# A change to a kernel

A Trainium2 kernel in Tile. Each change is traced through the code before it is run; then its result is given, and at the end why.

## The inputs

From the reference program:

~~~python
kernel_name = 'mk_seq_preln_d2_jaxref_r4_2d83eb'
~~~

The reference program's inputs, by name, type and shape:

~~~text
L0_attn_x: float32 [2, 1024, 512]
L0_attn_Wq: float32 [16, 512, 32]
L0_attn_bq: float32 [16, 32]
L0_attn_Wk: float32 [16, 512, 32]
L0_attn_bk: float32 [16, 32]
L0_attn_Wv: float32 [16, 512, 32]
L0_attn_bv: float32 [16, 32]
L0_attn_Wo: float32 [512, 512]
L0_attn_bo: float32 [512]
L0_ffn_gate_w: float32 [32, 512]
L0_ffn_w_gate_proj: float32 [32, 192, 512]
L0_ffn_w_up_proj: float32 [32, 192, 512]
L0_ffn_w_down_proj: float32 [32, 512, 192]
L1_attn_w_in: float32 [2048, 512]
L1_attn_w_param: float32 [2064, 512]
L1_attn_w_out: float32 [512, 1024]
L1_ffn_lut: float32 [16]
L1_ffn_gate_idx: int32 [1376, 512]
L1_ffn_up_idx: int32 [1376, 512]
L1_ffn_down_idx: int32 [512, 1376]
~~~

## The kernel

This version passes the check below. Parts that the changes do not touch are left out, as marked.

~~~python
from contextlib import ExitStack
from itertools import chain, islice
import concourse.bass as bass
import concourse.tile as tile
from concourse import mybir
from concourse._compat import with_exitstack
F32 = mybir.dt.float32
I32 = mybir.dt.int32
U32 = mybir.dt.uint32
BF16 = mybir.dt.bfloat16
AF = mybir.ActivationFunctionType
ALU = mybir.AluOpType
AX = mybir.AxisListType
PSUM = bass.MemoryType.PSUM
DRAM = bass.MemoryType.DRAM
P = 128
B, T, D = 2, 1024, 512
NT = B * T
NBLK = NT // P
NCC = D // P
LN_EPS = 1e-5
F32_MIN = -3.4028234663852886e38
H, DH = 16, 32
NG = H // 4
TBLK = T // P
E, I, TOPK = 32, 192, 8
NPAIR = E // 2
NHC = 2 * I // P
TT = 512
NTT = NT // TT
CAPB = 5
CAP = CAPB * P
FRONTB = 2
BACK = CAP - FRONTB * P
ROW = D + 1 + E
SH, SD, CT = 16, 64, 8
NHP = SH // 2
NCH = 8
ST = 128
NST = T // ST
NSEQ = ST // 64
SCH = ST // CT
FI, NLUT = 1376, 16
NFC = (FI + P - 1) // P
FTAIL = FI - (NFC - 1) * P
def _moments(nc, g, x_sb, blk, mv):
    stats = g["small"].tile([P, 6], F32, tag="ln_st", name="ln_st")
    nc.vector.bn_stats(stats, x_sb[:, blk, :])
    nc.vector.bn_aggr(mv, stats)
def _norms(nc, g, x_sb, blocks):
    n = len(blocks)
    mv = g["small"].tile([P, n, 2], F32, tag="ln_mv", name="ln_mv")
    for i, blk in enumerate(blocks):
        _moments(nc, g, x_sb, blk, mv[:, i, :])
    rstd = g["small"].tile([P, n], F32, tag="ln_rs", name="ln_rs")
    nc.scalar.activation(rstd, mv[:, :, 1], AF.Sqrt, bias=g["eps"])
    return mv, rstd
def _normed(nc, x_sb, i, blk, norms, pool, row):
    mv, rstd = norms
    xn = pool.tile([P, row[1]], F32, tag=row[0], name="ln_xn")[:, :D]
    nc.vector.tensor_scalar(
        xn, x_sb[:, blk, :], mv[:, i, 0:1], rstd[:, i : i + 1], ALU.subtract, ALU.mult
    )
    return xn
def _turn(nc, g, xn, blk, xnT, psum, tag):
    pt = psum.tile([P, NCC, P], F32, tag=tag, name="ln_pt")
    for cc in range(NCC):
        nc.tensor.transpose(pt[:, cc, :], xn[:, cc * P : (cc + 1) * P], g["ident"])
    nc.scalar.copy(xnT[:, :, blk * P : (blk + 1) * P], pt)
def _layer_norm(nc, g, x_sb, blocks, xnT, pool, psum, tag):
    norms = _norms(nc, g, x_sb, blocks)
    nc.vector.reciprocal(norms[1], norms[1])
    for i, blk in enumerate(blocks):
        xn = _normed(nc, x_sb, i, blk, norms, pool, ("ln_xn", D))
        _turn(nc, g, xn, blk, xnT, psum, tag)
class _Router:
    def __init__(self, tc, g, x_sb, a, pool, rows, acc, left, ready):
# ... lines 78 to 81 left out
        self.earlier = self.mask = None
        self.over = pool.tile([P, 1], I32, tag="over", name="over")
        self.wr = pool.tile([P, NCC, E], F32, tag="wr", name="wr")
        nc.scalar.dma_start(out=self.wr, in_=a["wr"])
        self.ones = pool.tile([P, P], F32, tag="ones", name="ones")
        nc.gpsimd.memset(self.ones, 1.0)
        self.before = pool.tile([P, P], F32, tag="before", name="before")
# ... lines 89 to 92 left out
        self.number = pool.tile([P, NBLK], I32, tag="number", name="number")
        nc.gpsimd.iota(self.number, pattern=[[P, NBLK]], base=0, channel_multiplier=1)
        self.spare = pool.tile([P, NBLK, TOPK], I32, tag="spare", name="spare")
# ... lines 96 to 99 left out
        self.first = pool.tile([P, E], I32, tag="first", name="first")
        nc.gpsimd.iota(self.first, pattern=[[CAP, E]], base=1, channel_multiplier=0)
        self.last = pool.tile([P, E], I32, tag="last", name="last")
        nc.gpsimd.iota(self.last, pattern=[[CAP, E]], base=CAP, channel_multiplier=0)
        self.room = pool.tile([P, E], F32, tag="room", name="room")
    def count(self, more):
        s = self.pool.tile([P, E], F32, tag="earlier", name="earlier", bufs=3)
        if self.earlier is None:
            self.tc.nc.vector.tensor_copy(s, more)
        else:
            self.tc.nc.vector.tensor_tensor(s, self.earlier, more, ALU.add)
        self.earlier = s
    def total(self, bank):
        total = bank("p", [P, E])
        self.tc.nc.tensor.matmul(total, lhsT=self.ones, rhs=self.earlier, start=True, stop=True)
        return total
    def second(self, bank):
        nc = self.tc.nc
        nc.vector.tensor_scalar(
            self.room, self.total(bank), -1.0, float(CAP), ALU.mult, ALU.add
        )
        nc.vector.tensor_scalar(self.room, self.room, float(BACK), None, ALU.min)
        self.earlier = None
    def route(self, blocks, wk, row_of, bank, apart=False):
# ... lines 124 to 128 left out
        mv = g["small"].tile([P, n, 2], F32, tag="ln_mv", name="ln_mv")
# ... lines 130 to 137 left out
        rstd = g["small"].tile([P, n], F32, tag="ln_rs", name="ln_rs")
# ... lines 139 to 142 left out
        logits = wk.tile([P, n, E], F32, tag="logits", name="logits")
# ... lines 144 to 153 left out
        for row in xr:
# ... lines 155 to 157 left out
            xT.append(wk.tile([P, NCC, P], F32, tag="rt_xT", name="rt_xT", bufs=n))
# ... lines 159 to 168 left out
        top = wk.tile([P, n, TOPK], F32, tag="top", name="top")
        left = wk.tile([P, n, E], F32, tag="left", name="left")
# ... lines 171 to 176 left out
        chosen = wk.tile([P, n, E], F32, tag="chosen", name="chosen")
# ... lines 178 to 190 left out
        valid = wk.tile([P, n, E], F32, tag="valid", name="valid")
        key = wk.tile([P, n, E], F32, tag="key", name="key")
        def each(t):
            return t.unsqueeze(1).to_broadcast([P, n, E])
# ... lines 195 to 202 left out
        slot = wk.tile([P, n, TOPK], F32, tag="slot", name="slot")
        for i in range(n):
            nc.vector.max(slot[:, i, :], key[:, i, :])
        idx = self.pool.tile([P, n, TOPK], U32, tag="idx", name="idx", bufs=3)
        none = wk.tile([P, n, TOPK], F32, tag="none", name="none")
# ... lines 208 to 211 left out
        ex = wk.tile([P, n, E], F32, tag="ex", name="ex")
# ... lines 213 to 218 left out
        den = wk.tile([P, n], F32, tag="den", name="den")
# ... lines 220 to 227 left out
        miss = wk.tile([P, n, E], F32, tag="miss", name="miss")
# ... lines 229 to 253 left out
    def finish(self, bank):
        nc = self.tc.nc
        more = self.pool.tile([P, E], F32, tag="more", name="more")
        nc.vector.tensor_tensor(more, self.total(bank), self.room, ALU.subtract)
        most = self.pool.tile([P, 1], F32, tag="most", name="most")
        nc.vector.tensor_reduce(most, more, AX.X, ALU.max)
        nc.vector.tensor_scalar(self.over, most, 0.0, None, ALU.is_gt)
def _after(tc, later, earlier, kind=mybir.DependencyClass.Sync):
    tc.add_manual_dep(
        later.ins, earlier.ins.name, mybir.DependencyInfo(kind, mybir.DependencyReason.DATA)
    )
def _attention(tc, g, x_sb, a, router, gates, load_gates, make_experts):
    nc = tc.nc
    rows, acc, ready = router.rows, router.acc, router.ready
    with ExitStack() as ctx:
        wp = ctx.enter_context(tc.tile_pool(name="at_w", bufs=1, side="right"))
        ps_f = ctx.enter_context(tc.tile_pool(name="at_ps_f", bufs=2, space=PSUM))
        dr = ctx.enter_context(tc.tile_pool(name="at_dr", bufs=2, space=DRAM))
        inner = ctx.enter_context(ExitStack())
        kv = inner.enter_context(tc.tile_pool(name="at_kv", bufs=1))
        wk = inner.enter_context(tc.tile_pool(name="at_wk", bufs=2))
        pp = inner.enter_context(tc.tile_pool(name="at_p", bufs=1))
        rp = inner.enter_context(tc.tile_pool(name="at_row", bufs=4))
        ps_s = inner.enter_context(tc.tile_pool(name="at_ps_s", bufs=4, space=PSUM))
        ps_y = inner.enter_context(tc.tile_pool(name="at_ps_y", bufs=2, space=PSUM))
        def load_x(blocks):
            for blk in blocks:
                nc.sync.dma_start(
                    out=x_sb[:, blk, :], in_=a["x"][blk * P : (blk + 1) * P, :]
                )
        w = {}
        def load_w(n, tag):
            w[n] = wp.tile([P, NCC, D], F32, tag=tag, name=n)
            nc.sync.dma_start(out=w[n], in_=a[n])
        def load_qk(n):
            w[n] = (
                gates.tile([P, NCC, 2 * I], F32, tag="wgu", name=n, bufs=2),
                wp.tile([P, NCC, P], F32, tag=n, name=n),
            )
            for t, c in zip(w[n], (0, 2 * I)):
                nc.sync.dma_start(out=t, in_=a[n][:, :, c : c + t.shape[2]])
# ... lines 295 to 300 left out
        cmask = wp.tile([P, P], F32, tag="cmask", name="cmask")
        nc.scalar.dma_start(out=cmask, in_=a["consts"][:, 3, :])
        bqk = wp.tile([P, 2, NG], F32, tag="bqk", name="bqk")
        nc.scalar.dma_start(out=bqk, in_=a["bqk"])
        bqs = wp.tile([P, NG], F32, tag="bqs", name="bqs")
        bvo = wp.tile([P, 2, D], F32, tag="bvo", name="bvo")
        for i in range(2):
            nc.scalar.dma_start(out=bvo[:, i, :], in_=a["bvo"][i].partition_broadcast(P))
        blank = rp.tile([P, ROW], F32, tag="row", name="blank")
        nc.gpsimd.memset(blank, 0.0)
        nob = wp.tile([P, 1], I32, tag="nob", name="nob")
        nc.gpsimd.iota(nob, pattern=[[0, 1]], base=NT, channel_multiplier=1)
        nc.gpsimd.tensor_copy(blank[:, D : D + 1], nob)
        def clear():
            for n in range(E * CAPB):
                yield rows[1 + n * P : 1 + (n + 1) * P, :], blank
            for n in range(NBLK + 1):
                yield acc[1][n * P : (n + 1) * P, :], blank[:, :D]
            yield acc[0][NT : NT + P, :], blank[:, :D]
        clearing = clear()
        def clear_some(n, after):
            for dst, src in islice(clearing, n):
                t = nc.sync.dma_start(out=dst, in_=src)
                _after(tc, t, after)
                if src is blank:
                    ready.append(t)
        qa = [kv.tile([P, 2, T], F32, tag=f"qa{i}", name=f"qa{i}") for i in range(2)]
        ka = [kv.tile([P, 2, T], F32, tag=f"ka{i}", name=f"ka{i}") for i in range(2)]
        nm = kv.tile([P, 4, P], F32, tag="nm", name="nm")
        xnT = kv.tile([P, NCC, T], F32, tag="xnT", name="xnT")
        v = kv.tile([P, TBLK, H // 2, 3, DH], F32, tag="v", name="v")
# ... lines 332 to 354 left out
        def output_bias(b):
            for blk in range(b * TBLK, (b + 1) * TBLK):
                tc.keep_in_program_order(
                    nc.gpsimd.tensor_tensor(
                        x_sb[:, blk, :], x_sb[:, blk, :], bvo[:, 1, :], ALU.add
                    )
                )
                yield
        def project_v(b):
            for sb in range(TBLK):
                pv = ps_f.tile([P, D], F32, tag="f", name="pv")
# ... lines 366 to 380 left out
        def project_qk(i):
# ... lines 382 to 385 left out
            for hf in range(2):
                tok = slice(hf * 512, (hf + 1) * 512)
                for s, (dst, wn) in enumerate(((q, "wq"), (k, "wk"))):
                    pq = ps_f.tile([P, 512], F32, tag="f", name="pq")
# ... lines 390 to 428 left out
        def maxima(i, psum, tag):
            q, k = qa[i % 2], ka[i % 2]
            mx = mxs[i] = g["small"].tile(
# ... lines 432 to 435 left out
            for unit in units:
                sp = [psum.tile([P, 512], F32, tag=tag, name="sp") for _ in range(2)]
# ... lines 438 to 452 left out
                for hh in range(2):
                    for (tb, pr, k0, k1), (c0, c1) in zip(unit, at):
                        m = mx[:, tb, pr, hh]
                        if k1 == tb + 1:
                            c1 -= P
                            junk = wk.tile([P, P], F32, tag="junk", name="junk", bufs=1)
# ... lines 459 to 469 left out
        def fold(i, hf):
# ... lines 471 to 478 left out
            pt = ps_s.tile([P, 4, P], F32, tag="s", name="nm_ps")
# ... lines 480 to 490 left out
        def finish(i, qt, y):
            gi = i % NG
            sums = dr.tile([4, 512], F32, tag="sums", name="sums")
            inv = dr.tile([4, 512], F32, tag="inv", name="inv")
            raw = wk.tile([P, 2, 512], F32, tag="raw", name="raw", bufs=1)
# ... lines 496 to 500 left out
            sm = g["small"].tile([P, 16], F32, tag="sm", name="sm", bufs=2)
# ... lines 502 to 505 left out
            rb = wk.tile([P, 2, 512], F32, tag="rb", name="rb", bufs=1)
# ... lines 507 to 518 left out
        def scores(i, qt, kb):
# ... lines 520 to 522 left out
            for j in range(4):
                half = slice((j % 2) * 64, (j % 2) * 64 + 64)
                st = ps_s.tile([P, 512], F32, tag="s", name="st")
# ... lines 526 to 534 left out
                if n < TBLK:
                    pT = router.pool.tile([P, ROW], F32, tag=f"row{n}", name="pT")[:, :512]
                else:
                    pT = pp.tile([P, 512], F32, tag=f"p{n}", name="pT")
# ... lines 539 to 565 left out
        def project_out(b, y):
            for tb in range(TBLK):
                po = ps_f.tile([P, D], F32, tag="f", name="po")
                for cc in range(NCC):
                    nc.tensor.matmul(
                        po, lhsT=y[:, cc, tb * P : (tb + 1) * P], rhs=w["wo"][:, cc, :],
                        start=cc == 0, stop=cc == NCC - 1,
                    )
                blk = b * TBLK + tb
                nc.vector.tensor_tensor(x_sb[:, blk, :], x_sb[:, blk, :], po, ALU.add)
                yield
        def run(steps):
            for _ in steps:
                pass
        def route_first():
            ready, sent = [], []
            def bank(tag, shape):
                return ps_f.tile(shape, F32, tag="f", name="rt_" + tag)
            def row_of(blk):
                return rp.tile([P, ROW], F32, tag="row", name="row")
            def routing():
                for blk in range(0, TBLK, 2):
                    while blk > 2 * len(sent) + 2:
                        yield
                    routed = yield from router.route([blk, blk + 1], wk, row_of, bank)
                    ready.append(router.send(routed, range(TOPK)))
                    yield
            def sending():
                for _ in range(TBLK // 2):
                    while not ready:
                        yield
                    yield from ready.pop(0)
                    sent.append(True)
            return routing(), sending()
        def route_last(y):
            experts = make_experts()
            psum = ctx.enter_context(tc.tile_pool(name="rt_ps", bufs=1, space=PSUM))
            router.mask = None
            experts.banks = {"g": (psum, "g", 3), "t": (psum, "t", 2), "o": (ps_f, "f", 2)}
            def bank(tag, shape):
                if tag == "t":
                    return psum.tile(shape, F32, tag="t", name="rt_t", bufs=2)
                return psum.tile(shape, F32, tag="p", name="rt_" + tag)
            def row_of(blk):
                return router.pool.tile(
                    [P, ROW], F32, tag=f"row{blk % TBLK}", name="row"
                )
# ... lines 613 to 616 left out
            for i, blocks in enumerate(parts):
                sk = ctx.enter_context(tc.tile_pool(name=f"rt_wk{i}", bufs=1))
                routes.append(router.route(blocks, sk, row_of, bank, apart=True))
            routed = {}
            def go(r, n=1):
                for _ in range(n):
                    done = advance(routes[r])
                    if done:
                        routed[r] = done[0]
                        run(router.send(routed[r], range(places[r])))
# ... lines 627 to 646 left out
        def advance(routing):
            try:
                next(routing)
            except StopIteration as end:
                return [end.value] if end.value else []
            return []
        def first_groups():
            run(normalise(0))
            nc.vector.tensor_scalar(bqs, bqk[:, 0, :], DH**-0.5, None, ALU.mult)
            run(project_qk(0))
            other = chain(project_v(0), project_qk(1))
            for u, _ in enumerate(maxima(0, ps_s, "s")):
                if u % 3:
                    next(other)
            run(fold(0, 0))
            run(fold(0, 1))
            load_w("wo", "wvo")
        def group(i, beside, sending):
            b, gi = divmod(i, NG)
            if gi == 0:
                yT[0] = wp.tile([P, NG, T], F32, tag="yT", name="yT")
# ... lines 668 to 672 left out
            def one(n):
                nonlocal y
                qt, kb = blocks[n]
                if kb == 0:
                    y = [ps_y.tile([P, 512], F32, tag="y", name="y") for _ in range(2)]
                values(i, qt, kb, made[n], y)
# ... lines 679 to 751 left out
def _look_up(tc, g, a, pool, lut, ffn_w):
    nc = tc.nc
    half = FI // 2
    pieces = []
    for src, dst in (("gidx", "wg"), ("uidx", "wu")):
        for cc in range(NCC):
            for hf in range(2):
                cols = slice(hf * half, (hf + 1) * half)
                pieces.append((P, half, a[src][:, cc, cols], ffn_w[dst][:, cc, cols]))
    for fc in range(NFC - 1):
        pieces.append((P, D, a["didx"][:, fc, :], ffn_w["wd"][:, fc, :]))
    pieces.append((FTAIL, D, a["didx_tail"], ffn_w["wd_tail"]))
    def load(n, width, src, dst):
        idx = pool.tile([P, half], I32, tag="idx", name="idx", bufs=2)[:n, :width]
        nc.sync.dma_start(out=idx, in_=src)
        return idx
    def shorten(idx, n, width, src, dst):
        short = pool.tile([P, half], BF16, tag="short", name="short", bufs=2)[:n, :width]
        nc.scalar.copy(short, idx)
        return short
    idx = load(*pieces[0])
    yield
    short = shorten(idx, *pieces[0])
    for i, (n, width, src, dst) in enumerate(pieces):
        more = pieces[i + 1 : i + 2]
        acc = pool.tile([P, half], F32, tag="acc", name="acc", bufs=2)[:n, :width]
        for k in range(NLUT):
# ... lines 779 to 782 left out
            else:
                hit = pool.tile([P, half], BF16, tag="hit", name="hit", bufs=2)[:n, :width]
# ... lines 785 to 797 left out
def _expert_gates(tc, a, loaded):
    nc = tc.nc
    HB = P // 2
    def load(e, pool, bufs):
        wgu = pool.tile([P, NCC, 2 * I], F32, tag="wgu", name="wgu", bufs=bufs)
        m, t = ((0, P), (HB, 0))[e % 2]
        for s, n in enumerate(("wg", "wu")):
            src = a[n][e // 2]
# ... lines 806 to 809 left out
            nc.sync.dma_start(
                out=wgu[:, :, 2 * P + s * HB : 2 * P + (s + 1) * HB],
                in_=src[:, :, c + t : c + t + HB],
            )
        loaded[e] = wgu
    return load
class _Experts:
    def __init__(self, tc, g, a, router, pools, gates, load_gates, loaded):
# ... lines 818 to 821 left out
        self.banks = {}
        order = [(0, 0), (1, 0), (2, 0), (0, 1), (1, 1)]
        for n in range(3, E):
            order += [(n, 0), (n - 1, 1)]
        self.order = order + [(E - 1, 1)]
        self.xg, self.wds, self.turned, self.made = {}, {}, {}, {}
        self.turn = 0
        self.both = False
    def bank(self, kind, shape, name):
        pool, tag, bufs = self.banks[kind]
        return pool.tile(shape, F32, tag=tag, name=name, bufs=bufs)
    def expert(self, p):
        return E - 1 - self.order[p][0]
    def blocks(self, p):
        return (FRONTB, CAPB - FRONTB)[self.order[p][1]]
    def load_rows(self, p):
        if p >= len(self.order):
            return
        tc, e, n = self.tc, self.expert(p), self.blocks(p)
        back = self.order[p][1]
        xg = self.wk.tile([P, CAPB - FRONTB, ROW], F32, tag="xg", name="xg", bufs=3)[:, :n]
        needed = [
            s for sent in self.router.sent[: 1 + back] for s in chain(*sent[: E - e])
        ]
        r = 1 + e * CAP + back * FRONTB * P
        got = tc.nc.sync.dma_start(
            out=xg,
            in_=self.router.rows[r : r + n * P, :].rearrange("(n p) d -> p n d", p=P),
        )
        for s in needed:
            _after(tc, got, s)
        tc.declare_no_dep(
            got.ins, group="sent", keep=[s.ins for s in needed],
            reason="the others bring no row of this part",
        )
        tc.add_to_no_dep_group("read", got.ins)
        self.xg[p] = xg
    def load_weights(self, n):
# ... lines 860 to 864 left out
        HB = P // 2
        nc = self.tc.nc
        wd = self.wds[n] = self.dw.tile([P, 2, D], F32, tag="wd", name="wd", bufs=4)
        src = self.a["wd"][e // 2]
        nc.sync.dma_start(out=wd[:, 0, :], in_=src[:, e % 2 * 2, :])
        tail = src[e % 2 * HB : (e % 2 + 1) * HB, 1, :]
        for r in (0, HB):
            nc.sync.dma_start(out=wd[r : r + HB, 1, :], in_=tail)
    def begin_turn(self, p):
        if p >= len(self.order):
            return
        nc, n, xg = self.tc.nc, self.blocks(p), self.xg[p]
        most = CAPB - FRONTB
        xgT = self.wk.tile([P, NCC, most * P], F32, tag="xgT", name="xgT", bufs=2)
        tok = self.wk.tile([P, most], U32, tag="tok", name="tok", bufs=4)[:, :n]
        rw = self.wk.tile([P, most], F32, tag="rw", name="rw", bufs=4)[:, :n]
        nc.vector.tensor_copy(rw, xg[:, :, D + 1 + self.expert(p)])
        nc.vector.tensor_copy(tok, xg[:, :, D])
        self.turned[p] = xgT, tok, rw
    def turn_block(self, p, j):
        if p >= len(self.order) or j >= self.blocks(p):
            return
        nc, xg, xgT = self.tc.nc, self.xg[p], self.turned[p][0]
        pt = self.bank("t", [P, NCC, P], "xg_ps")
        for cc in range(NCC):
            nc.tensor.transpose(pt[:, cc, :], xg[:, j, cc * P : (cc + 1) * P], self.g["ident"])
        nc.scalar.copy(xgT[:, :, j * P : (j + 1) * P], pt)
    def gates(self, p, m):
        nc = self.tc.nc
        HB = P // 2
        cols = self.blocks(p) * P
        xgT, wgu = self.turned[p][0], self.loaded[self.expert(p)]
        pg = self.bank("g", [P, (CAPB - FRONTB) * P], "pg")[:, :cols]
        for cc in range(NCC):
            nc.tensor.matmul(
                pg, lhsT=wgu[:, cc, m * P : (m + 1) * P], rhs=xgT[:, cc, :cols],
                start=cc == 0, stop=cc == NCC - 1,
            )
        most = (CAPB - FRONTB) * P
        if m == 0:
            hT = self.wk.tile([P, most], F32, tag="hT", name="hT", bufs=2)
            hU = self.wk.tile([P, FRONTB * P], F32, tag="hU", name="hU", bufs=2)
            s = self.wk.tile([P, most], F32, tag="s", name="s", bufs=3)
            self.made[p] = hT, hU, s
            nc.scalar.activation(s[:, :cols], pg, AF.Silu)
        elif m == 1:
            hT, hU, s = self.made[p]
            nc.vector.tensor_tensor(hT[:, :cols], s[:, :cols], pg, ALU.mult)
        else:
            hU = self.made[p][1]
            s = self.wk.tile([P, most], F32, tag="s", name="s", bufs=3)
            nc.scalar.activation(s[HB:, :cols], pg[:HB], AF.Silu)
            low = cols - P
            for r, c0, c1 in ((0, 0, low), (HB, low, cols)):
                nc.vector.tensor_tensor(
                    hU[r : r + HB, : c1 - c0], s[HB:, c0:c1], pg[HB:, c0:c1], ALU.mult
                )
    def down(self, p, part):
        if p < 0:
            return
        nc = self.tc.nc
        HB = P // 2
        n = self.blocks(p)
        pairs = ((0, n - 1),) + tuple((j,) for j in range(1, n - 1))
        if part >= len(pairs):
            return
        hT, hU, _ = self.made[p]
        wd, (_, tok, rw) = self.wds[self.order[p][0]], self.turned[p]
        pair = pairs[part]
        po = [self.bank("o", [P, D], "yo") for _ in pair]
        for o, j in zip(po, pair):
            nc.tensor.matmul(
                o, lhsT=hT[:, j * P : (j + 1) * P], rhs=wd[:, 0, :], start=True, stop=False
            )
        for o, j in zip(po, pair):
            r, c = (HB, 0) if j == n - 1 else (0, j * P)
            nc.tensor.matmul(
                o, lhsT=hU[r : r + HB, c : c + P], rhs=wd[r : r + HB, 1, :],
                start=False, stop=True,
            )
        for o, j in zip(po, pair):
            y = self.wk.tile([P, D], F32, tag="y", name="y", bufs=6)
            nc.scalar.activation(y, o, AF.Copy, scale=rw[:, j : j + 1])
            to = self.turn % 2 if self.both else 1
            nc.gpsimd.indirect_dma_start(
                out=self.router.acc[to][:, :],
                out_offset=bass.IndirectOffsetOnAxis(ap=tok[:, j : j + 1], axis=0),
                in_=y, in_offset=None, compute_op=ALU.add,
            )
            self.turn += 1
    def part(self, p):
        back = self.order[p - 1] if p else (0, 0)
        if back[1]:
            self.load_weights(back[0] + 3)
# ... lines 959 to 963 left out
        self.down(p - 1, 0)
# ... lines 965 to 968 left out
        self.down(p - 1, 1)
# ... lines 970 to 972 left out
    def ahead(self):
# ... lines 974 to 983 left out
        for p in range(2):
            back = self.order[p]
            self.gates(p, 0)
            self.begin_turn(p + 1)
# ... lines 988 to 990 left out
            self.down(p - 1, 0)
# ... lines 992 to 996 left out
    def rest(self, sends, fetch):
        tc, a = self.tc, self.a
        nc = tc.nc
        with ExitStack() as ctx:
            def pool(name, bufs, space=None):
                kw = {} if space is None else {"space": space}
                return ctx.enter_context(
                    tc.tile_pool(name=name, bufs=bufs, reuse_waits="tile", **kw)
                )
            self.banks = {
                "g": (pool("se_ps_g", 4, PSUM), "g", 4),
                "t": (pool("se_ps_t", 2, PSUM), "t", 2),
                "o": (pool("se_ps_o", 2, PSUM), "o", 2),
            }
            lk = pool("se_lk", 1)
            self.both = True
            def send(k):
                for routed, places in sends:
                    if places == [k]:
                        for _ in self.router.send(routed, places):
                            pass
# ... lines 1018 to 1021 left out
            lut = lk.tile([P, NLUT], F32, tag="lut", name="lut")
            nc.scalar.dma_start(out=lut, in_=a["lut"][0].partition_broadcast(P))
            look_up = _look_up(tc, self.g, a, lk, lut, self.ffn_w)
            next(look_up)
            for p in range(2, len(self.order)):
                n, back = self.order[p]
                if p == 2:
                    send(2)
                elif not back and n < TOPK:
                    send(n)
                for i, _ in enumerate(self.part(p)):
                    for _ in range(1 + back + (i == 0)):
                        next(look_up, None)
                if back and n >= TOPK:
                    next(fetch, None)
            for i in range(2):
                self.down(len(self.order) - 1, i)
            for _ in chain(look_up, fetch):
                pass
def _left_over(tc, g, x_sb, a, left, acc):
    nc = tc.nc
    with ExitStack() as ctx:
        wp = ctx.enter_context(tc.tile_pool(name="ex_w", bufs=1))
        wk = ctx.enter_context(tc.tile_pool(name="ex_wk", bufs=1))
        ps_g = ctx.enter_context(tc.tile_pool(name="ex_ps_g", bufs=3, space=PSUM))
        ps_u = ctx.enter_context(tc.tile_pool(name="ex_ps_u", bufs=3, space=PSUM))
        ps_o = ctx.enter_context(tc.tile_pool(name="ex_ps_o", bufs=2, space=PSUM))
        dr = ctx.enter_context(tc.tile_pool(name="ex_dr", bufs=1, space=DRAM))
        wT = dr.tile([E, NT], F32, tag="wT", name="wT")
        for grp in range(NBLK // 4):
            lw = wk.tile([P, 4, E], F32, tag="lw", name="lw")
# ... lines 1053 to 1056 left out
            pt = ps_o.tile([P, P], F32, tag="o", name="wt_ps")
            nc.tensor.transpose(pt, lw.rearrange("p b e -> p (b e)"), g["ident"])
            wt = wk.tile([P, P], F32, tag="wt", name="wt")
# ... lines 1060 to 1063 left out
        for tt in range(NTT):
            blocks = range(tt * (TT // P), (tt + 1) * (TT // P))
            xnT = wk.tile([P, NCC, TT], F32, tag="xnT", name="xnT")
# ... lines 1067 to 1072 left out
            for pair in range(NPAIR):
                w = {}
                for n, m in (("wg", 2 * I), ("wu", 2 * I), ("wd", D)):
                    w[n] = wp.tile([P, NCC if n != "wd" else NHC, m], F32, tag=n, name=n)
                    nc.sync.dma_start(out=w[n], in_=a[n][pair])
                rw = wk.tile([P, NHC, TT], F32, tag="rw", name="rw")
                e0, e1 = (wT[2 * pair + e, tok] for e in range(2))
                nc.scalar.dma_start(out=rw[:, 0, :], in_=e0.partition_broadcast(P))
                nc.scalar.dma_start(out=rw[: P // 2, 1, :], in_=e0.partition_broadcast(P // 2))
                nc.scalar.dma_start(out=rw[P // 2 :, 1, :], in_=e1.partition_broadcast(P // 2))
                nc.scalar.dma_start(out=rw[:, 2, :], in_=e1.partition_broadcast(P))
                hT = wk.tile([P, NHC, TT], F32, tag="hT", name="hT")
                for c in range(NHC):
                    pg = ps_g.tile([P, TT], F32, tag="g", name="pg")
                    pu = ps_u.tile([P, TT], F32, tag="u", name="pu")
# ... lines 1088 to 1096 left out
                    s = wk.tile([P, TT], F32, tag="s", name="s", bufs=2)
# ... lines 1098 to 1100 left out
                for j, blk in enumerate(blocks):
                    po = ps_o.tile([P, D], F32, tag="o", name="po")
                    for c in range(NHC):
                        nc.tensor.matmul(
                            po, lhsT=hT[:, c, j * P : (j + 1) * P], rhs=w["wd"][:, c, :],
                            start=c == 0, stop=c == NHC - 1,
                        )
                    nc.vector.tensor_tensor(x_sb[:, blk, :], x_sb[:, blk, :], po, ALU.add)
        nc.sync.dma_start(out=acc[:NT, :].rearrange("(n p) d -> p n d", p=P), in_=x_sb)
def _state_space(tc, g, a, w, acc, x3, then):
    nc = tc.nc
    HB = P // 2
    NROW = B * SCH
    with ExitStack() as ctx:
        def pool(name, bufs, space=None):
            kw = {} if space is None else {"space": space}
            return ctx.enter_context(
                tc.tile_pool(name=name, bufs=bufs, reuse_waits="tile", **kw)
            )
        one = pool("ss_one", 1)
        xp = pool("ss_x", 2)
        big = pool("ss_big", 2)
        wk = pool("ss_wk", 2)
        ps_f = pool("ss_ps_f", 2, PSUM)
        ps_t = pool("ss_ps_t", 2, PSUM)
        ps_c = pool("ss_ps_c", 1, PSUM)
        dr = pool("ss_dr", 3, DRAM)
        tri = one.tile([P, P], F32, tag="tri", name="tri")
        nc.scalar.dma_start(out=tri, in_=a["consts"][:, 1, :])
        wdt = one.tile([P, NCC, SH], F32, tag="wdt", name="wdt")
        nc.scalar.dma_start(out=wdt, in_=a["wdt"])
        mask = one.tile([P, P], F32, tag="mask", name="mask")
        nc.vector.tensor_scalar(mask, tri, 1.0, 1e30, ALU.subtract, ALU.mult)
        def block(st, b):
            return (b * T + st * ST) // P
        xs, xT, cs_rows, csT, gate, ft = {}, {}, {}, {}, {}, {}
        def prepare(st):
            x = xs[st] = xp.tile([P, B, D], F32, tag="x", name="x", bufs=3)
            part = wk.tile([P, B, D], F32, tag="part", name="part", bufs=1)
            for b in range(B):
                r = slice(block(st, b) * P, (block(st, b) + 1) * P)
                nc.sync.dma_start(out=x[:, b, :], in_=acc[0][r, :])
                nc.sync.dma_start(out=part[:, b, :], in_=acc[1][r, :])
            mv = g["small"].tile([P, B, 2], F32, tag="ln_mv", name="ln_mv")
            for b in range(B):
                nc.vector.tensor_tensor(x[:, b, :], x[:, b, :], part[:, b, :], ALU.add)
                stats = g["small"].tile([P, 6], F32, tag="ln_st", name="ln_st")
                nc.vector.bn_stats(stats, x[:, b, :])
                nc.vector.bn_aggr(mv[:, b, :], stats)
            rstd = g["small"].tile([P, B], F32, tag="ln_rs", name="ln_rs")
# ... lines 1151 to 1153 left out
            t = xT[st] = xp.tile([P, NCC, B, ST], F32, tag="xT", name="xT")
            for b in range(B):
                xn = wk.tile([P, D], F32, tag="xn", name="xn")
# ... lines 1157 to 1160 left out
                pt = ps_t.tile([P, NCC, P], F32, tag="t", name="xn_ps")
# ... lines 1162 to 1165 left out
            pd = ps_t.tile([P, B, SH], F32, tag="t", name="dt_ps")
# ... lines 1167 to 1172 left out
            dt = wk.tile([P, B, SH], F32, tag="dt", name="dt", bufs=1)
            nc.vector.tensor_copy(dt, pd)
            dt_rows = dr.tile([B, ST, SH], F32, tag="dt_rows", name="dt_rows")
            nc.sync.dma_start(out=dt_rows.rearrange("b p h -> p b h"), in_=dt)
            d = wk.tile([NROW, P], F32, tag="d", name="d", bufs=1)
# ... lines 1178 to 1180 left out
            neg = wk.tile([NROW, P], F32, tag="neg", name="neg", bufs=1)
# ... lines 1182 to 1186 left out
            la = wk.tile([NROW, P], F32, tag="la", name="la", bufs=1)
            def order(ap):
                return ap.rearrange("n (t h) -> n h t", t=CT)
            nc.vector.tensor_tensor(
                la.rearrange("n (h t) -> n h t", t=CT), order(neg), order(d), ALU.subtract
            )
            yield
            pt = ps_t.tile([P, NROW], F32, tag="t", name="la_ps")
            nc.tensor.transpose(pt, la, g["ident"][:NROW, :NROW])
            laT = wk.tile([P, NROW], F32, tag="laT", name="laT", bufs=1)
            nc.vector.tensor_copy(laT, pt)
            pc = ps_t.tile([P, P + NROW], F32, tag="t", name="cs_ps")
            nc.tensor.matmul(pc[:NROW, :P], lhsT=laT, rhs=tri, start=True, stop=True)
            nc.tensor.matmul(pc[:, P:], lhsT=tri, rhs=laT, start=True, stop=True)
            c = csT[st] = wk.tile([P, NROW], F32, tag="csT", name="csT", bufs=3)
            nc.vector.tensor_copy(c, pc[:, P:])
            nc.vector.tensor_copy(la, pc[:NROW, :P])
            rows = cs_rows[st] = dr.tile([B, NSEQ, NCH, P], F32, tag="cs_rows", name="cs_rows")
            nc.sync.dma_start(out=rows.rearrange("b s c p -> (b s c) p"), in_=la)
            yield
        def features(st):
            f = ft[st] = {}
            def group(wn, c0):
                pf = ps_f.tile([P, B, ST], F32, tag="f", name="pf")
                for cc in range(NCC):
                    nc.tensor.matmul(
                        pf, lhsT=w[wn][:, cc, c0 : c0 + P], rhs=xT[st][:, cc],
                        start=cc == 0, stop=cc == NCC - 1,
                    )
                return pf
            for n, wn in (("b", "wb"), ("c", "wc"), ("x", "win")):
                f[n] = big.tile([P, SCH, SH, CT], F32, tag="ft_" + n, name="ft_" + n)
                for hp in range(NHP):
                    pf = group(wn, hp * P)
                    for b in range(B):
                        for h2 in range(2):
                            dst = f[n][b * HB : (b + 1) * HB, :, 2 * hp + h2, :]
                            src = pf[h2 * HB : (h2 + 1) * HB, b, :].rearrange(
                                "p (c t) -> p c t", t=CT
# ... lines 1226 to 1232 left out
            gate[st] = big.tile([P, B, NHP, ST], F32, tag="gate", name="gate")
# ... lines 1234 to 1240 left out
        def rows_of(c):
            return [(s, b, b * SCH + s * NCH + c) for s in range(NSEQ) for b in range(B)]
        def begin(k):
            st, c = divmod(k, NCH)
            f = ft[st]
            csb = wk.tile([P, NSEQ, B, P], F32, tag="csb", name="csb", bufs=3)
# ... lines 1247 to 1250 left out
            pt = ps_t.tile([P, 2, NSEQ, P], F32, tag="t", name="bx_ps")
# ... lines 1252 to 1254 left out
            bx = wk.tile([P, 2, NSEQ, B, SD], F32, tag="bx", name="bx")
            nc.scalar.copy(bx.rearrange("p k s b d -> p k s (b d)"), pt)
            dec = wk.tile([P, NSEQ, B, P], F32, tag="dec", name="dec")
# ... lines 1258 to 1264 left out
            if c < NCH - 1:
                xd = wk.tile([P, NSEQ, B, SD], F32, tag="xd", name="xd")
# ... lines 1267 to 1271 left out
            if c > 0:
                ec = wk.tile([P, NSEQ, P], F32, tag="ec", name="ec")
# ... lines 1274 to 1276 left out
                cd = wk.tile([P, NSEQ, P], F32, tag="cd", name="cd")
                nc.gpsimd.tensor_tensor(cd, f["c"][:, c :: NCH, :], ec, ALU.mult)
            return bx, dec, xd, cd, ec
        def weights(k, dec):
            st, c = divmod(k, NCH)
            f = ft[st]
            ps_cb = [
                ps_c.tile([P, NSEQ, P], F32, tag=f"cb{b}", name=f"cb{b}") for b in range(B)
# ... lines 1285 to 1293 left out
            wgt = wk.tile([P, NSEQ, B, P], F32, tag="wgt", name="wgt")
# ... lines 1295 to 1298 left out
        def products(k, bx, xd, cd, ec, wgt):
            st, c = divmod(k, NCH)
            last = c == NCH - 1
            if not last:
                ps_st = ps_c.tile([P, NSEQ, SD], F32, tag="st", name="ps_st")
# ... lines 1304 to 1310 left out
            ps_y = ps_c.tile([P, NSEQ, P], F32, tag="y", name="ps_y")
# ... lines 1312 to 1330 left out
            if not last:
                new = wk.tile([P, NSEQ, SD], F32, tag="state", name="state")
# ... lines 1333 to 1350 left out
        def project_out(st):
            for b in range(B):
                po = ps_t.tile([P, D], F32, tag="t", name="so")
# ... lines 1354 to 1363 left out
        def step(it, n=1):
            for _ in range(n):
                next(it, None)
# ... lines 1367 to 1402 left out
def _feed_forward(tc, g, wg, wu, wd, x3, out):
    nc = tc.nc
    with ExitStack() as ctx:
        def pool(name, bufs, space=None):
            kw = {} if space is None else {"space": space}
            return ctx.enter_context(
                tc.tile_pool(name=name, bufs=bufs, reuse_waits="tile", **kw)
            )
# ... lines 1411 to 1415 left out
        def rows(fc):
            return FTAIL if fc == NFC - 1 else P
        def tokens(tt):
            return [b * TBLK + 2 * tt + i for i in range(2) for b in range(B)]
        def normalise(tt):
            x = wk.tile([P, TT // P, D], F32, tag="x", name="x")
            xT = wk.tile([P, NCC, TT], F32, tag="xT", name="xT")
            for j, blk in enumerate(tokens(tt)):
                nc.sync.dma_start(out=x[:, j, :], in_=x3[blk * P : (blk + 1) * P, :])
            _layer_norm(nc, g, x, range(TT // P), xT, wk, ps_t, "t")
            return x, xT
        def down(tt, hT, x):
            for j, blk in enumerate(tokens(tt)):
                po = ps_o.tile([P, D], F32, tag="o", name="po")
                for fc in range(NFC):
                    n = rows(fc)
                    nc.tensor.matmul(
                        po, lhsT=hT[:n, fc, j * P : (j + 1) * P], rhs=wd[:n, fc, :],
                        start=fc == 0, stop=fc == NFC - 1,
                    )
                nc.vector.tensor_tensor(x[:, j, :], x[:, j, :], po, ALU.add)
                nc.sync.dma_start(out=out[blk * P : (blk + 1) * P, :], in_=x[:, j, :])
        ready = normalise(0)
        pending = None
        for tt in range(NTT):
            x, xT = ready
            hT = wk.tile([P, NFC, TT], F32, tag="hT", name="hT")
            for fc in range(NFC):
                n = rows(fc)
                pg = ps_g.tile([P, TT], F32, tag="g", name="pg")
                pu = ps_u.tile([P, TT], F32, tag="u", name="pu")
# ... lines 1447 to 1455 left out
                s = wk.tile([P, TT], F32, tag="s", name="s")
# ... lines 1457 to 1465 left out
def kernel_body(ctx: ExitStack, tc: tile.TileContext, a: dict, out: bass.AP):
    nc = tc.nc
    const = ctx.enter_context(tc.tile_pool(name="const", bufs=1))
    small = ctx.enter_context(tc.tile_pool(name="small", bufs=4))
    dram = ctx.enter_context(tc.tile_pool(name="dram", bufs=1, space=DRAM))
    ident = const.tile([P, P], F32, tag="ident", name="ident")
    nc.scalar.dma_start(out=ident, in_=a["consts"][:, 0, :])
    eps = const.tile([P, 1], F32, tag="eps", name="eps")
# ... lines 1474 to 1477 left out
    rows = dram.tile([1 + E * CAP + NT * TOPK, ROW], F32, tag="rows", name="rows")
    acc = [dram.tile([NT + P, D], F32, tag=f"acc{i}", name=f"acc{i}") for i in range(2)]
    x3 = dram.tile([NT, D], F32, tag="x3", name="x3")
    ffn_w = {
        "wg": dram.tile([P, NCC, FI], F32, tag="f_wg", name="f_wg"),
        "wu": dram.tile([P, NCC, FI], F32, tag="f_wu", name="f_wu"),
        "wd": dram.tile([P, NFC - 1, D], F32, tag="f_wd", name="f_wd"),
        "wd_tail": dram.tile([FTAIL, D], F32, tag="f_wdt", name="f_wdt"),
    }
    left = dram.tile([NT, E], F32, tag="left", name="left")
    first = ExitStack()
    pool = first.enter_context(tc.tile_pool(name="route", bufs=1))
    with tc.tile_pool(name="tokens", bufs=1, side="right") as tok:
        x_sb = tok.tile([P, NBLK, D], F32, tag="x", name="x_sb")
        router = _Router(tc, g, x_sb, a, pool, rows, acc, left, [])
        gates = first.enter_context(tc.tile_pool(name="se_w", bufs=1))
        loaded = {}
        load_gates = _expert_gates(tc, a, loaded)
        def make_experts():
            pools = [
                first.enter_context(tc.tile_pool(name=n, bufs=1, reuse_waits="tile"))
                for n in ("se_wk", "se_dw")
            ]
            return _Experts(tc, g, a, router, pools, gates, load_gates, loaded)
# ... lines 1502 to 1507 left out
    wo = second.enter_context(
        tc.tile_pool(name="ss_wo", bufs=1, side="right", reuse_waits="tile")
    )
    third = ExitStack()
    wf = third.enter_context(
        tc.tile_pool(name="ss_wf", bufs=1, side="right", reuse_waits="tile")
    )
    w = {n: wf.tile([P, NCC, m], F32, tag=n, name=n)
         for n, m in (("wb", SH * SD), ("wc", SH * SD), ("win", 2 * SH * SD))}
    w["wout"] = wo.tile([P, NHP, D], F32, tag="wout", name="wout")
    def fetch():
        for n in ("wb", "wc", "win"):
            for c in range(0, w[n].shape[2], 512):
                nc.sync.dma_start(out=w[n][:, :, c : c + 512], in_=a[n][:, :, c : c + 512])
                yield
        nc.sync.dma_start(out=w["wout"], in_=a["wout"])
        yield
# ... lines 1525 to 1529 left out
    def last_weights():
        third.close()
        lw = second.enter_context(
            tc.tile_pool(name="ff_w", bufs=1, side="right", reuse_waits="tile")
        )
        wg = lw.tile([P, NCC, FI], F32, tag="wg", name="wg")
        wu = lw.tile([P, NCC, FI], F32, tag="wu", name="wu")
# ... lines 1537 to 1539 left out
        wd = lw.tile([P, NFC, D], F32, tag="wd", name="wd")
# ... lines 1541 to 1546 left out
def _constants():
    import numpy as np
    head, tok = np.divmod(np.arange(P), CT)
    time = tok * SH + head
    tri = (time[:, None] <= time[None, :]).astype(np.float32)
    strict = (time[:, None] > time[None, :]).astype(np.float32)
    causal = np.triu(np.full((P, P), F32_MIN, np.float32), k=1)
    return np.ascontiguousarray(
        np.stack([np.eye(P, dtype=np.float32), tri, strict, causal], axis=1)
    )
# ... lines 1557 to 1559 left out
    def rows(m):
        k, n = m.shape
        return m.reshape(k // P, P, n).transpose(1, 0, 2)
    def heads(w):
        return rows(w.transpose(1, 0, 2).reshape(D, H * DH))
    def experts(w):
        return w.reshape(NPAIR, 2 * I, NCC, P).transpose(0, 3, 2, 1)
    params = i["L1_attn_w_param"].reshape(SH, 1 + 2 * SD, D)
    down = i["L1_ffn_down_idx"].T
# ... lines 1569 to 1596 left out
def kernel(**inputs):
# ... lines 1598 to 1604 left out
    for name, arr in layout(inputs).items():
        arrays[f"in_{name}_dram"] = arr
        aps[name] = nc.dram_tensor(
            f"in_{name}_dram", arr.shape, _mybir.dt.from_np(arr.dtype), kind="ExternalInput"
        ).ap()
    out = nc.dram_tensor("out_0_dram", (NT, D), F32, kind="ExternalOutput").ap()
# ... lines 1611 to 1615 left out
~~~

## The check

Each version is built for the chip and then run in the instruction-level simulator with its race detector on. The run must end, and the outputs must be finite and agree with the reference within bounds. A version can fail by a data race, a semaphore race, a deadlock, NaN or inf, wrong values, a read of memory that it has not written, or a refusal by the build. The simulator fills memory that was never written with NaN and refuses most reads of bytes that still belong to an earlier tile. Tile gives a tile its slot at its first write; tiles of one tag take their slots in the order in which the code first writes them, while other ready work may be reordered; a deadlock over slots is found when the kernel is built.

## Change 1, to the kernel above

~~~diff
--- before.py
+++ after.py
@@ -914,34 +914,39 @@
             hU = self.made[p][1]
             s = self.wk.tile([P, most], F32, tag="s", name="s", bufs=3)
             nc.scalar.activation(s[HB:, :cols], pg[:HB], AF.Silu)
-            low = cols - P
+            low = cols // 2
             for r, c0, c1 in ((0, 0, low), (HB, low, cols)):
                 nc.vector.tensor_tensor(
                     hU[r : r + HB, : c1 - c0], s[HB:, c0:c1], pg[HB:, c0:c1], ALU.mult
                 )
-    def down(self, p, part):
+    def down(self, p):
         if p < 0:
             return
         nc = self.tc.nc
         HB = P // 2
         n = self.blocks(p)
-        pairs = ((0, n - 1),) + tuple((j,) for j in range(1, n - 1))
-        if part >= len(pairs):
-            return
         hT, hU, _ = self.made[p]
         wd, (_, tok, rw) = self.wds[self.order[p][0]], self.turned[p]
-        pair = pairs[part]
+        pair = (0, n - 1) + tuple(range(1, n - 1))
         po = [self.bank("o", [P, D], "yo") for _ in pair]
         for o, j in zip(po, pair):
             nc.tensor.matmul(
                 o, lhsT=hT[:, j * P : (j + 1) * P], rhs=wd[:, 0, :], start=True, stop=False
             )
         for o, j in zip(po, pair):
-            r, c = (HB, 0) if j == n - 1 else (0, j * P)
-            nc.tensor.matmul(
-                o, lhsT=hU[r : r + HB, c : c + P], rhs=wd[r : r + HB, 1, :],
-                start=False, stop=True,
-            )
+            c = j * P - (n * HB if j == n - 1 else 0)
+            if j in (0, n - 1):
+                r = HB if j else 0
+                nc.tensor.matmul(
+                    o, lhsT=hU[r : r + HB, c : c + P], rhs=wd[r : r + HB, 1, :],
+                    start=False, stop=True,
+                )
+            else:
+                for r, c in ((0, c), (HB, 0)):
+                    nc.tensor.matmul(
+                        o[r : r + HB], lhsT=hU[r : r + HB, c : c + HB],
+                        rhs=wd[r : r + HB, 1, :], start=False, stop=True,
+                    )
         for o, j in zip(po, pair):
             y = self.wk.tile([P, D], F32, tag="y", name="y", bufs=6)
             nc.scalar.activation(y, o, AF.Copy, scale=rw[:, j : j + 1])
@@ -961,12 +966,11 @@
         yield
         for j in range(2):
             self.turn_block(p + 1, j)
-        self.down(p - 1, 0)
+        self.down(p - 1)
         yield
         self.gates(p, 1)
         yield
         self.turn_block(p + 1, 2)
-        self.down(p - 1, 1)
         self.gates(p, 2)
         self.load_rows(p + 3)
         yield
@@ -988,7 +992,7 @@
             yield
             for j in range(2):
                 self.turn_block(p + 1, j)
-            self.down(p - 1, 0)
+            self.down(p - 1)
             yield
             self.gates(p, 1)
             yield
@@ -1004,9 +1008,9 @@
                     tc.tile_pool(name=name, bufs=bufs, reuse_waits="tile", **kw)
                 )
             self.banks = {
-                "g": (pool("se_ps_g", 4, PSUM), "g", 4),
+                "g": (pool("se_ps_g", 3, PSUM), "g", 3),
                 "t": (pool("se_ps_t", 2, PSUM), "t", 2),
-                "o": (pool("se_ps_o", 2, PSUM), "o", 2),
+                "o": (pool("se_ps_o", 3, PSUM), "o", 3),
             }
             lk = pool("se_lk", 1)
             self.both = True
@@ -1034,8 +1038,7 @@
                         next(look_up, None)
                 if back and n >= TOPK:
                     next(fetch, None)
-            for i in range(2):
-                self.down(len(self.order) - 1, i)
+            self.down(len(self.order) - 1)
             for _ in chain(look_up, fetch):
                 pass
 def _left_over(tc, g, x_sb, a, left, acc):
~~~

### Trace

**Step 1. The hunks in order.**
- `gates`, m = 2: `low` goes from `cols - P` to `cols // 2`. This changes the column split of `hU` between its two partition halves.
- `down`: the `part` argument is dropped. All n blocks are handled in one call, with n tiles of PSUM kind "o" in `po`.
- `down`, second loop: new offsets `c`. The middle block gets two matmuls into `o[0:64]` and `o[64:128]`.
- `part`: one `down(p - 1)` replaces two calls.
- `ahead`: `down(p - 1, 0)` becomes `down(p - 1)`.
- `rest`: PSUM pool `se_ps_g` goes from 4 to 3 slots and `se_ps_o` from 2 to 3.
- End of `rest`: one final `down`.

**Step 2. Writes of `hU`.** `blocks(p)` gives n = 2 (front) or n = 3 (back). `hU` is [128, 256].
- n = 2: cols = 256 and low = 128, as before.
- n = 3: cols = 384 and low = 192. `hU[0:64, :192]` holds tokens 0..191 and `hU[64:128, :192]` holds tokens 192..383.

Both fit in 256 columns. Columns 192..255 of both halves stay unwritten for n = 3.

**Step 3. Reads of `hU`.** Does any read pass the written columns or take the wrong tokens?
- n = 2: `pair` = (0, 1). For j = 0, c = 0 and r = 0. For j = 1, c = 128 − 128 = 0 and r = 64, which gives tokens 128..255. Both are right.
- n = 3: `pair` = (0, 2, 1). For j = 0, `hU[0:64, 0:128]` gives tokens 0..127.
- j = 2: c = 256 − 192 = 64, so `hU[64:128, 64:192]` gives tokens 256..383.
- j = 1: c = 128. `hU[0:64, 128:192]` gives tokens 128..191 into `o[0:64]`. `hU[64:128, 0:64]` gives tokens 192..255 into `o[64:128]`.

The highest column read is 191. `load_weights` writes `tail` to both halves of `wd[:, 1, :]` (`for r in (0, HB)`), so either `r` contracts against the same weights. The indices and values agree.

**Step 4. Slots of kind "o" in `rest`.** The banks total 3 + 2 + 3 = 8: `pg` is 1536 B padded to a bank, and "t" and "o" tiles are 2 KiB each. A back part needs three live `yo` tiles and has three slots. The next `down` waits for the `activation(y, o, ...)` reads, which depend on matmuls already issued, on `rw`, written earlier in `begin_turn`, and on a `y` slot (bufs = 6, freed by the indirect DMAs). No cycle forms.

**Step 5. Slots of kind "g", now 3.** Each `pg` is released by its Silu or its `tensor_tensor` reads. `gates(p, 2)` reads it from ScalarE and from VectorE. These readers need `s` (bufs = 3), `hT` and `hU` (bufs = 2), which are freed by the `down` of part p − 2, written earlier in the code. One slot fewer costs overlap only.

**Step 6. Does a three-block `down` ever meet the two-slot pool?** `route_last` sets `"o": (ps_f, "f", 2)`, and three tiles there would deadlock: the third first matmul would wait for a release that depends on the second loop. `ahead` runs `for p in range(2)`, so it calls `down(-1)`, which returns, and `down(0)`. `order[0]` = (0, 0) is a front part with n = 2, and two slots suffice.

`rest` replaces `self.banks` and starts at p = 2 with `down(1)`, where `order[1]` = (1, 0) and n = 2. The first back part is `order[3]` = (0, 1), handled by `down(3)` inside `part(4)` with three slots. The last call has `order[-1]` = (31, 1), n = 3, and the same pool. The deadlock does not arise. The remaining lines of `ahead` and `part` are left out.

**Step 7. Accumulation flags.** For n = 3 the first loop issues three `start=True` matmuls, each over [128, 512] of its own bank. The Trainium skill, "PSUM — Partial Sum Buffer", states that a first matmul clears the written-bits of its bank on the quadrants it writes and then sets them on its columns. All four quadrants × 512 columns are therefore set. The two halves with `start=False` add onto quadrants 0–1 and 2–3. The sums are right. Both halves carry `stop=True`, which the same page describes as having no effect on the bits.

**Step 8. Legality of the new matmuls.** First half: operands start at partition 0, K = 64, M = 64, output at partition 0, tile (0, 0). Second half: operands at partition 64, output at partition 64, tile (64, 64). The Trainium skill, "TensorE: Matmul & The Clock Gate", gives the row tile from the operands' start partition and the column tile from the output's, at 0/32/64/96. Both positions are legal and N = 512 fits one bank.

**Step 9. Neighbours on TensorE in the second loop, n = 3.**

| Matmul | Row tile | Bank | Output partitions |
|---|---|---|---|
| j = 0 | 0 | A | 0..127 |
| j = 2 | 64 | B | 0..127 |
| j = 1, r = 0 | 0 | C | 0..63 |
| j = 1, r = 64 | 64 | C | 64..127 |

The j = 0 and j = 2 matmuls use different row tiles, and the old `pairs` gave them separate banks. The last two are new: consecutive writes from different row tiles into the one tile `o`, that is, one bank.

Does anything order them? Their output partitions are disjoint, so they share no bytes. Two TensorE instructions get queue order only, and matmuls on different row tiles run at the same time, a few nanoseconds apart. The PSUM page of the Trainium skill quotes the vendor: different column tiles may share a bank on disjoint partitions, but different row tiles cannot access the same bank at the same time, and software must synchronise them. No `_after` or other wait stands between these two matmuls.

**Step 10. The point against that finding.** The measured row-tile collision was for one bank × quadrant. Here the writes cover quadrants 0–1 and 2–3. The vendor's rule for row tiles is stated per bank, without the quadrant allowance given to two different engines. A detector working per quadrant would let the pair through, and one working per bank flags it. The per-bank wording is the one that applies to row tiles, so the finding stands with this doubt.

**Step 11. Removed call and the scatter-adds.** Removing `down(p - 1, 1)` removes no explicit wait. The three indirect DMAs keep the order 0, 2, 1, and `self.turn` advances once per block as before. Same-tile accesses to `acc[to]` are tracked as they were. Each `activation` reads the whole `o` and so depends on both halves.

**Step 12. Weighing.** Indices, slot counts, the bank total and the flags all close. One fault remains: the two half-matmuls of the middle block write bank C from row tiles 0 and 64 with only queue order between them. It is first met in `down(3)` and recurs in all 32 back parts on every schedule. The forecast is a PSUM bank conflict reported as a data race. The version passes if conflicts are judged per quadrant.

Verdict before the run: it fails with a data race (chance of passing: 40 in 100).

### Result

The version passed the check.

## Why change 1 passed

A near version failed with a data race:

~~~text
PsumBankConflict: PSUM bank conflict (core 0): PE WRITE(yo_11687) and the earlier PE WRITE(yo_11687) both use PSUM bank 5, partitions 0-31, and nothing orders them: the earlier instruction is PE instruction #1822 and engine PE is only synchronized with PE instructions through #1804. PSUM collision: two Tensor Engine matmuls from different row tiles (stationary operands at SBUF partitions 0 and 64, tiling mode 64x128) write the same PSUM bank quadrant (partitions 0-127 and 0-127) without ordering. The PE array runs different row tiles of one tiling mode concurrently; on trn2 this is NRT error 1004 (PSUM_COLLISION) at 4 or more fp32 columns per matmul and silently wrong sums at 1-2 columns.
[cut]
~~~

From that version to this one:

~~~diff
--- before.py
+++ after.py
@@ -915,5 +915,6 @@
             s = self.wk.tile([P, most], F32, tag="s", name="s", bufs=3)
             nc.scalar.activation(s[HB:, :cols], pg[:HB], AF.Silu)
-            for r, c0, c1 in ((0, 0, cols - P), (HB, P, cols)):
+            low = cols // 2
+            for r, c0, c1 in ((0, 0, low), (HB, low, cols)):
                 nc.vector.tensor_tensor(
                     hU[r : r + HB, : c1 - c0], s[HB:, c0:c1], pg[HB:, c0:c1], ALU.mult
@@ -934,14 +935,17 @@
             )
         for o, j in zip(po, pair):
+            c = j * P - (n * HB if j == n - 1 else 0)
             if j in (0, n - 1):
-                pieces = ((HB if j else 0, 0, D),)
+                r = HB if j else 0
+                nc.tensor.matmul(
+                    o, lhsT=hU[r : r + HB, c : c + P], rhs=wd[r : r + HB, 1, :],
+                    start=False, stop=True,
+                )
             else:
-                pieces = ((0, 0, D // 2), (HB, D // 2, D))
-            for r, c0, c1 in pieces:
-                c = (j - 1 if r else j) * P
-                nc.tensor.matmul(
-                    o[:, c0:c1], lhsT=hU[r : r + HB, c : c + P], rhs=wd[r : r + HB, 1, c0:c1],
-                    start=False, stop=c1 == D,
-                )
+                for r, c in ((0, c), (HB, 0)):
+                    nc.tensor.matmul(
+                        o[r : r + HB], lhsT=hU[r : r + HB, c : c + HB],
+                        rhs=wd[r : r + HB, 1, :], start=False, stop=True,
+                    )
         for o, j in zip(po, pair):
             y = self.wk.tile([P, D], F32, tag="y", name="y", bufs=6)
~~~

The riskiest place is the middle block of a back part (n = 3, j = 1), where row tiles 0 and 64 write one `yo` tile with no wait between them. The line that keeps it right is `o[r : r + HB]`. Row tile 0 writes partitions 0..63 (quadrants 0–1) and row tile 64 writes partitions 64..127 (quadrants 2–3). `low = cols // 2` = 192 puts the operands in place for it: tokens 128..191 lie in `hU[0:64, 128:192]` and tokens 192..255 in `hU[64:128, 0:64]`.

The near version split by columns. `pieces = ((0, 0, D // 2), (HB, D // 2, D))` wrote `o[:, 0:256]` and `o[:, 256:512]`, both on all 128 partitions. This is the pair in the message, since no other block of `down` sends two 64-row matmuls into one `yo` tile: `yo_11687` twice, stationary operands at partitions 0 and 64, "partitions 0-127 and 0-127".

The deciding rule comes from the message: different row tiles of one tiling mode conflict when they write the same bank quadrant unordered. The Trainium skill, "PSUM — Partial Sum Buffer", measures the same case per bank × quadrant. Its vendor quotation is stricter than the message and forbids row tiles the whole bank. Whether the chip tolerates this pair in disjoint quadrants is not run, and the simulator pass does not settle it.

The trace in hindsight. Step 10 went wrong. It stated the right facts, quadrants 0–1 against 2–3, and then concluded: "The per-bank wording is the one that applies to row tiles, so the finding stands". It assumed that the check follows the vendor sentence. The skill page cited in step 9 gives bank × quadrant as the unit of the collision error, of the rule for guarding PSUM, and of the measured row-tile case. With `o[r : r + HB]` printed, that unit shows no overlap, and the forecast should have leaned to a pass with the chip left open.

Step 12 is therefore false where it says "One fault remains" and that it recurs "on every schedule". The pair is issued in all 32 back parts, and the check accepted it. Step 9 is accurate on tiles and partitions. The counts in steps 2 to 8 and 11 hold on recount, and the trace named no second fault. Step 5 is wrong on one point that changes nothing: `down` does not read `s` (`hT, hU, _ = self.made[p]`), so its slots are freed by the multiplies in `gates`, and only `hT` and `hU` wait for `down`.

To carry over. When two unordered matmuls from different row tiles write one PSUM tile, list the 32-partition quadrants each output covers: a column split shared all four and was reported, while a split at partition 64 shared none and passed the check. The stricter per-bank vendor wording leaves the second form open for the chip.
